# Whole kernel: fused cross-attention plus top-1 routed expert FFN, with hand-placed semaphores across five engines

A Trainium2 kernel in raw Bass, reviewed for correctness before it was run.

## The reference

~~~python
import numpy as np
import jax
import jax.numpy as jnp
def _softmax(x, axis=-1):
    return jax.nn.softmax(x, axis=axis)
def _gelu(x):
    return jax.nn.gelu(x, approximate=True)
def _silu(x):
    return jax.nn.silu(x)
def _sigmoid(x):
    return jax.nn.sigmoid(x)
def _layernorm(x, axis=-1, eps=1e-05):
    m = jnp.mean(x, axis=axis, keepdims=True)
    v = jnp.var(x, axis=axis, keepdims=True)
    return (x - m) / jnp.sqrt(v + eps)
def _scatter_add(tgt, idx, src, axis=0):
    return tgt.at[idx].add(src)
def _segment_sum(src, seg, n):
    return jax.ops.segment_sum(src, seg, n)
kernel_name = 'mk_xattn_ffn_d1_seqx_r4_37f202'
def setup_inputs(seed: int=0):
    np.random.seed(seed)
    _w = jnp.asarray
    def _rec_inputs():
        import jax
        import jax.numpy as jnp
        _rk = jax.random.key(seed)
        x = -0.0003929 + 0.9999 * jax.random.normal(jax.random.fold_in(_rk, 1), (8, 112, 256), jnp.float32)
        _lenS = 112 - jax.random.randint(jax.random.fold_in(_rk, 7), (8,), 0, max(1, 112 // 4) + 1, jnp.int32)
        _lenS2 = 375 - jax.random.randint(jax.random.fold_in(_rk, 8), (8,), 0, max(1, 375 // 4) + 1, jnp.int32)
        _ctx_1024P = jax.random.normal(jax.random.fold_in(_rk, 11), (8, 16, 256), jnp.float32)
        _ctx_1024c = jax.random.dirichlet(jax.random.fold_in(_rk, 511), 0.3 * jnp.ones((16,), jnp.float32), (8, 375))
        _ctx_1024t = jnp.einsum('bsk,bkd->bsd', _ctx_1024c, _ctx_1024P)
        _ctx_1024t = _ctx_1024t * jax.lax.rsqrt(jnp.mean(jnp.square(_ctx_1024t)) + 1e-12) * 0.953939
        ctx_1024 = 4.13588e-05 + 0.999923 * (_ctx_1024t + 0.3 * jax.random.normal(jax.random.fold_in(_rk, 611), (8, 375, 256), jnp.float32))
        return (x, ctx_1024)
    x, ctx_1024 = _rec_inputs()
    def _L0_xattn_setup():
        import jax, jax.numpy as jnp
        import numpy as np
        key = jax.random.key(seed)
        k1, k2 = jax.random.split(key)
        B, L, V, D = (8, 512, 256, 256)
        hidden_states = jax.random.normal(k1, (B, L, D), dtype=jnp.float32)
        visual_hidden_state = jax.random.normal(k2, (B, V, D), dtype=jnp.float32)
        return {'hidden_states': hidden_states, 'visual_hidden_state': visual_hidden_state}
    _L0_xattn_all = _L0_xattn_setup()
    _L0_xattn_in = {k: v for k, v in _L0_xattn_all.items() if k in ()}
    del _L0_xattn_all
    def _L0_ffn_setup():
        import jax, jax.numpy as jnp
        import numpy as np
        NUM_EXPERTS = 8
        N_EMBD = 256
        D_FF = 4 * N_EMBD
        B, S = (4, 512)
        key = jax.random.key(seed)
        ks = jax.random.split(key, 6)
        x = jax.random.normal(ks[0], (B, S, N_EMBD), dtype=jnp.float32)
        gate_w = jax.random.normal(ks[1], (N_EMBD, NUM_EXPERTS), dtype=jnp.float32) * 0.02
        w1 = jax.random.normal(ks[2], (NUM_EXPERTS, N_EMBD, D_FF), dtype=jnp.float32) * 0.02
        b1 = jnp.zeros((NUM_EXPERTS, D_FF), dtype=jnp.float32)
        w2 = jax.random.normal(ks[3], (NUM_EXPERTS, D_FF, N_EMBD), dtype=jnp.float32) * 0.02
        b2 = jnp.zeros((NUM_EXPERTS, N_EMBD), dtype=jnp.float32)
        return {'x': x, 'gate_w': gate_w, 'w1': w1, 'b1': b1, 'w2': w2, 'b2': b2}
    _L0_ffn_all = _L0_ffn_setup()
    _L0_ffn_in = {k: v for k, v in _L0_ffn_all.items() if k in ('gate_w', 'w1', 'b1', 'w2', 'b2')}
    del _L0_ffn_all
    return {'x': x, 'ctx_1024': ctx_1024, 'L0_ffn_gate_w': _L0_ffn_in['gate_w'], 'L0_ffn_w1': _L0_ffn_in['w1'], 'L0_ffn_b1': _L0_ffn_in['b1'], 'L0_ffn_w2': _L0_ffn_in['w2'], 'L0_ffn_b2': _L0_ffn_in['b2']}
def reference(x, ctx_1024, L0_ffn_gate_w, L0_ffn_w1, L0_ffn_b1, L0_ffn_w2, L0_ffn_b2):
    import jax
    import jax.numpy as jnp
    def _L0_xattn_ref(hidden_states, visual_hidden_state):
        import jax, jax.numpy as jnp
        import numpy as np
        scores = jnp.einsum('bld,bvd->blv', hidden_states, visual_hidden_state)
        probs = jax.nn.softmax(scores, axis=-1)
        return jnp.einsum('blv,bvd->bld', probs, visual_hidden_state)
    def _L0_ffn_ref(x, gate_w, w1, b1, w2, b2):
        import jax, jax.numpy as jnp
        import numpy as np
        NUM_EXPERTS = 8
        N_EMBD = 256
        D_FF = 4 * N_EMBD
        B, S = (4, 512)
        Bb, Ss, D = x.shape
        x_flat = x.reshape(-1, D)
        router_logits = x_flat @ gate_w
        router_probs = jax.nn.softmax(router_logits, axis=-1)
        expert_idx = jnp.argmax(router_probs, axis=-1)
        expert_w = jnp.take_along_axis(router_probs, expert_idx[:, None], axis=1)[:, 0]
        out = jnp.zeros_like(x_flat)
        for e in range(NUM_EXPERTS):
            h = jax.nn.gelu(x_flat @ w1[e] + b1[e], approximate=False)
            y = h @ w2[e] + b2[e]
            sel = expert_idx == e
            out = out + jnp.where(sel, expert_w, 0.0)[:, None] * y
        return out.reshape(Bb, Ss, D)
    x = x + _L0_xattn_ref(_layernorm(x, axis=-1), ctx_1024)
    x = x + _L0_ffn_ref(_layernorm(x, axis=-1), L0_ffn_gate_w, L0_ffn_w1, L0_ffn_b1, L0_ffn_w2, L0_ffn_b2)
    return x
_drawn_inputs = setup_inputs
def setup_inputs(seed=0):
    import zlib
    import numpy as np
    out = dict(_drawn_inputs(seed))
    spreads = {'L0_ffn_b1': (0.0, 0.8), 'L0_ffn_b2': (0.0, 0.678)}
    factors = {'L0_ffn_gate_w': 3.27, 'L0_ffn_w1': 4.435, 'L0_ffn_w2': 4.143}
    for name, (base, spread) in spreads.items():
        noise = np.random.default_rng([zlib.crc32(name.encode()), seed]).standard_normal(out[name].shape)
        drawn = base * np.exp(spread * noise) if base else spread * noise
        out[name] = jnp.asarray(drawn.astype(out[name].dtype))
    for name, factor in factors.items():
        out[name] = (out[name] * factor).astype(out[name].dtype)
    return out
~~~

## The kernel

A first version; none has passed the check yet.

The kernel runs layernorm, cross-attention over a 375-row context and a residual for each batch. It then routes all 896 tokens to one of eight experts in 128-row tiles. The attention part is software-pipelined over batches on PE, ACT, DVE and Pool, with the first trips peeled off the loops. The routing part builds a slot-to-token table with small matmuls, gathers rows from DRAM, runs both expert layers with weights resident in SBUF, and scatters the results to the output.

~~~python
from contextlib import ExitStack
import concourse.bass as bass
from concourse import mybir
F32 = mybir.dt.float32
F16 = mybir.dt.float16
BF16 = mybir.dt.bfloat16
I32 = mybir.dt.int32
ALU = mybir.AluOpType
ACT = mybir.ActivationFunctionType
AX = mybir.AxisListType.X
P = 128
EPS = 1e-5
BIAS_PARTS = 3
SPLIT = 3
ROW = 260
def xattn_moe(nc, x, ctx_in, gate_w, w1, b1, w2, b2, out):
    B, L, D = x.shape
    V = ctx_in.shape[1]
    NE, _, F = w1.shape
    DC, FC = D // P, F // P
    VP = V // SPLIT
    T = B * L
    NT = (T + NE * (P - 1)) // P
    PASS = 1024
    COLS = 512
    assert D == DC * P and F == FC * P and VP * SPLIT == V and T < PASS and L <= P
    table = nc.dram_tensor("token_table", [T, ROW], F32).ap()
    b1_rows = nc.dram_tensor("b1_rows", [BIAS_PARTS, NE * F], BF16).ap()
    b2_rows = nc.dram_tensor("b2_rows", [BIAS_PARTS, NE * D], BF16).ap()
    BR = BIAS_PARTS * NE
    BW = NE * (F + D) // P
    out_rows = out.rearrange("b l d -> (b l) d")
    with ExitStack() as stack:
        def sb(name, shape, dt=F32):
            return stack.enter_context(nc.sbuf_tensor(name, shape, dt))
        def ps(name, shape, dt=F32):
            return stack.enter_context(nc.psum_tensor(name, shape, dt))
        def sem(name):
            return stack.enter_context(nc.semaphore(name))
        w1_sb = sb("w1_sb", [P, NE, DC, F])
        w2_sb = sb("w2_sb", [P, NE, FC, D])
        gate_sb = sb("gate_sb", [P, DC, NE])
        bias_sb = sb("bias_sb", [BR, F + D], BF16)
        row_expert = sb("row_expert", [BR, 1], I32)
        pick1 = sb("pick1", [BR, P], BF16)
        pick2 = sb("pick2", [BR, P], BF16)
        bias_f32 = sb("bias_f32", [P, BW])
        bias_rest = sb("bias_rest", [P, 2, BW])
        bias_split = sb("bias_split", [P, BIAS_PARTS, BW], BF16)
        ident = sb("ident", [P, P])
        before = sb("before", [L, P], F16)
        ones16 = sb("ones16", [L, P], F16)
        slot_iota = sb("slot_iota", [L, P])
        tile_iota = sb("tile_iota", [L, NT])
        expert_iota = sb("expert_iota", [L, NE])
        full_tiles = sb("full_tiles", [P, B])
        token_no = sb("token_no", [L, B])
        zeros = sb("zeros", [P, NE])
        x_sb = sb("x_sb", [L, B, D])
        ctx_room = sb("ctx_room", [P, B * SPLIT * D])
        ctx_sb = ctx_room[0:VP, :].rearrange("p (b t d) -> p b t d", t=SPLIT, d=D)
        ctx_stage = sb("ctx_stage", [VP, SPLIT, D])
        ctxT = sb("ctxT", [P, DC, SPLIT * VP])
        stat1 = sb("stat1", [L, 6])
        mv1 = sb("mv1", [L, 2])
        rstd1 = sb("rstd1", [L, 1])
        var1 = sb("var1", [L, 1])
        var2 = sb("var2", [L, 1])
        mv2 = sb("mv2", [L, 2])
        power = sb("power", [L, 1])
        xn = sb("xn", [L, D])
        xnT = sb("xnT", [P, DC, L])
        nmax = sb("nmax", [L, 1])
        probs = sb("probs", [L, SPLIT * VP])
        prob_sum = sb("prob_sum", [L, 1])
        prob_rec = sb("prob_rec", [L, 1])
        probsT = sb("probsT", [VP, SPLIT, L])
        tok = sb("tok", [L, B, ROW])
        stat2 = sb("stat2", [L, 6])
        x2n = sb("x2n", [L, D])
        x2T = sb("x2T", [P, DC, L])
        logits = sb("logits", [L, B, NE])
        lmax = sb("lmax", [L, B])
        nlmax = sb("nlmax", [L, 1])
        lexp = sb("lexp", [L, NE])
        lsum = sb("lsum", [L, 1])
        is_max = sb("is_max", [L, B, NE])
        keyed = sb("keyed", [L, B, NE])
        key = sb("key", [L, B])
        chosen = sb("chosen", [L, B, NE], F16)
        more = sb("more", [P, NE, B])
        ntiles = sb("ntiles", [P, NE])
        tile_end = sb("tile_end", [P, NE])
        tile_start = sb("tile_start", [P, NE])
        place = sb("place", [L, B, NE])
        mine = sb("mine", [L, B, NE])
        pos = sb("pos", [L, B])
        pos_i = sb("pos_i", [L, B], I32)
        slot_i = sb("slot_i", [L, B], I32)
        tile_i = sb("tile_i", [L, B], I32)
        slot_hot = sb("slot_hot", [L, B, P], F16)
        tile_hot = sb("tile_hot", [L, B, NT])
        tile_tok = sb("tile_tok", [L, B, NT], F16)
        past = sb("past", [BR, NT, NE])
        tile_expert = sb("tile_expert", [BR, NT])
        tile_expert_c = sb("tile_expert_c", [BR, NT])
        tile_expert_i = sb("tile_expert_i", [1, NT], I32)
        slot_token = sb("slot_token", [P, NT], I32)
        GB = 2
        rows = [sb(f"rows{i}", [P, ROW]) for i in range(GB)]
        act = ctx_room[:, 0:F]
        actT = ctx_room[:, F:2 * F].rearrange("p (c s) -> p c s", s=P)
        xs = ctx_room[:, 2 * F:2 * F + D]
        xsT = ctx_room[:, 2 * F + D:2 * F + 2 * D].rearrange("p (c s) -> p c s", s=P)
        kept_x1 = ctx_room[:, 2 * F + 2 * D:2 * F + (2 + NT) * D].rearrange("p (j d) -> p j d", d=D)
        kept_weight = sb("kept_weight", [P, NT])
        gather_from = [sb(f"gather_from{i}", [P, 1], I32) for i in range(GB)]
        scatter_to = [sb(f"scatter_to{i}", [P, 1], I32) for i in range(GB)]
        res = [sb(f"res{i}", [P, D]) for i in range(GB)]
        bank = [ps(f"bank{i}", [P, COLS]) for i in range(4)]
        pair = [ps(f"pair{i}", [P, 2 * COLS]) for i in range(2)]
        VN = SPLIT * VP
        ctxT_ps = pair[0]
        scores_ps = bank[0][0:L, 0:VN]
        probsT_ps = bank[1][0:VP, 0:SPLIT * L]
        values_ps = bank[2][0:L, 0:D]
        xnT_ps = bank[3][:, 0:DC * L]
        x2T_ps = pair[1][:, 0:DC * L]
        logit_ps = pair[1][0:L, COLS:COLS + NE]
        rank_ps = bank[0][:, 0:(B + 1) * NE]
        token_ps = bank[1][:, 0:NT]
        hid_ps = pair[0]
        actT_ps = pair[1]
        y_ps = bank[2][:, 0:D]
        xsT_ps = bank[3][:, 0:DC * P]
        x_head, x_tail, ctx_head, ctx_tail = (sem(n) for n in ("x_head", "x_tail", "ctx_head", "ctx_tail"))
        gate_loaded, bias_loaded = sem("gate_loaded"), sem("bias_loaded")
        bias_stored, bias_back, bias_cut = sem("bias_stored"), sem("bias_back"), sem("bias_cut")
        weights_loaded = sem("weights_loaded")
        consts_pool, consts_dve = sem("consts_pool"), sem("consts_dve")
        (staged, xn_stat, xn_mv, xn_rstd, xn_ready, transposed, xnT_ready, ctxT_lo, ctxT_hi, scored, max_ready,
         exp_ready, probs_turned, probsT_ready, valued, rec_ready, x1_ready, x2_stat, x2_mv, x2_rstd, x2_ready,
         x2_turned, x2T_ready, routed, logits_ready, lmax_ready, lexp_ready, weight_ready, row_stored) = (
            sem(n) for n in ("staged", "xn_stat", "xn_mv", "xn_rstd", "xn_ready", "transposed", "xnT_ready",
                             "ctxT_lo", "ctxT_hi", "scored", "max_ready", "exp_ready", "probs_turned",
                             "probsT_ready", "valued", "rec_ready", "x1_ready", "x2_stat", "x2_mv", "x2_rstd",
                             "x2_ready", "x2_turned", "x2T_ready", "routed", "logits_ready", "lmax_ready",
                             "lexp_ready", "weight_ready", "row_stored"))
        route, chosen_ready, ranked, hot_ready, listed, slots_ready, experts_ready = (
            sem(n) for n in ("route", "chosen_ready", "ranked", "hot_ready", "listed", "slots_ready",
                             "experts_ready"))
        (gathered0, gathered1, xs_ready, xs_turned, xsT_ready, hidden0, hidden1, gelu0, gelu1, act_turned0, act_turned1,
         actT_lo, actT_hi, projected, res_ready, scattered0, scattered1, rows_clear) = (
            sem(n) for n in ("gathered0", "gathered1", "xs_ready", "xs_turned", "xsT_ready", "hidden0", "hidden1", "gelu0",
                             "gelu1", "act_turned0", "act_turned1", "actT_lo", "actT_hi", "projected", "res_ready",
                             "scattered0", "scattered1", "rows_clear"))
        xn_var, x2_var, power_set = sem("xn_var"), sem("x2_var"), sem("power_set")
        indices_ready = sem("indices_ready")
        gathered, scattered = (gathered0, gathered1), (scattered0, scattered1)
        spare = {}
        def after_wait(engine):
            if engine not in spare:
                spare[engine] = engine.alloc_register(f"spare{len(spare)}")
                engine.reg_mov(spare[engine], 0)
            engine.reg_add(spare[engine], spare[engine], 1)
        block = stack.enter_context(nc.Block())
        @block.sync
        def _(sp):
            HEAD = 2
            MAIN = VP - VP % 16
            by_part = ctx_in.rearrange("b (p t) d -> p b t d", t=SPLIT)
            x_v = x.rearrange("b l d -> l b d")
            sp.dma_start(x_sb[:, 0:HEAD, :], x_v[:, 0:HEAD, :]).then_inc(x_head, 16)
            for lo, hi, loaded in ((0, HEAD, ctx_head), (HEAD, B, ctx_tail)):
                sp.dma_start(ctx_sb[0:MAIN, lo:hi], by_part[0:MAIN, lo:hi]).then_inc(loaded, 16)
                sp.dma_start(ctx_sb[MAIN:VP, lo:hi], by_part[MAIN:VP, lo:hi]).then_inc(loaded, 16)
                if lo == 0:
                    sp.dma_start(x_sb[:, HEAD:B, :], x_v[:, HEAD:B, :]).then_inc(x_tail, 16)
            sp.dma_start(gate_sb[:], gate_w.rearrange("(c p) e -> p c e", p=P)).then_inc(gate_loaded, 16)
            with sp.Fori(0, NE) as e:
                sp.dma_start(w1_sb[:, e], w1[e].rearrange("(c p) f -> p c f", p=P)).then_inc(weights_loaded, 16)
                sp.dma_start(w2_sb[:, e], w2[e].rearrange("(c p) d -> p c d", p=P)).then_inc(weights_loaded, 16)
        @block.gpsimd
        def _(pool):
            pool.dma_start(bias_f32[:, 0:NE * F // P], b1.rearrange("e f -> (e f)").rearrange("(p n) -> p n", p=P)
                           ).then_inc(bias_loaded, 16)
            pool.dma_start(bias_f32[:, NE * F // P:BW], b2.rearrange("e f -> (e f)").rearrange("(p n) -> p n", p=P)
                           ).then_inc(bias_loaded, 16)
            pool.memset(ident[:], 0.0).then_inc(consts_pool, 1)
            pool.memset(before[:], 1.0).then_inc(consts_pool, 1)
            pool.wait_ge(consts_pool, 2)
            pool.affine_select(out=ident[:], in_=ident[:], compare_op=ALU.not_equal, fill=1.0, base=0,
                               pattern=[[-1, P]], channel_multiplier=1).then_inc(consts_pool, 1)
            def stage(b):
                pool.tensor_copy(ctx_stage[:], ctx_sb[:, b]).then_inc(staged, 1)
            def inverse_std1(b):
                pool.wait_ge(xn_var, b + 1)
                pool.tensor_tensor(rstd1[:], var1[:], power[:], ALU.pow).then_inc(xn_rstd, 1)
            def inverse_std2(b):
                pool.wait_ge(x2_var, b + 1)
                pool.tensor_copy(tok[:, b, D:D + 1], mv2[:, 0:1])
                pool.tensor_tensor(tok[:, b, D + 1:D + 2], var2[:], power[:], ALU.pow).then_inc(x2_rstd, 1)
            pool.wait_ge(power_set, 1)
            inverse_std1(0)
            pool.wait_ge(ctx_head, 32)
            stage(0)
            inverse_std1(1)
            pool.affine_select(out=before[:], in_=before[:], compare_op=ALU.is_gt, fill=0.0, base=0,
                               pattern=[[1, P]], channel_multiplier=-1).then_inc(consts_pool, 1)
            pool.memset(ones16[:], 1.0).then_inc(consts_pool, 1)
            pool.iota(row_expert[:], [[0, 1]], base=0, channel_multiplier=1).then_inc(consts_pool, 1)
            pool.iota(slot_iota[:], [[1, P]], base=0, channel_multiplier=0,
                      allow_small_or_imprecise_dtypes=True).then_inc(consts_pool, 1)
            pool.iota(tile_iota[:], [[1, NT]], base=0, channel_multiplier=0,
                      allow_small_or_imprecise_dtypes=True).then_inc(consts_pool, 1)
            pool.iota(expert_iota[:], [[1, NE]], base=-NE, channel_multiplier=0,
                      allow_small_or_imprecise_dtypes=True).then_inc(consts_pool, 1)
            pool.iota(full_tiles[:], [[P, B]], base=0, channel_multiplier=0,
                      allow_small_or_imprecise_dtypes=True).then_inc(consts_pool, 1)
            pool.iota(token_no[:], [[L, B]], base=-PASS, channel_multiplier=1,
                      allow_small_or_imprecise_dtypes=True).then_inc(consts_pool, 1)
            pool.memset(zeros[:], 0.0).then_inc(consts_pool, 1)
            for i in range(GB):
                pool.memset(rows[i][:], 0.0).then_inc(rows_clear, 1)
            pool.wait_ge(transposed, 1)
            stage(1)
            inverse_std1(2)
            pool.wait_ge(ctx_tail, 32)
            pool.wait_ge(transposed, 2)
            stage(2)
            inverse_std2(0)
            pool.wait_ge(bias_cut, 3)
            pool.dma_start(b1_rows.rearrange("t (p n) -> p t n", p=P), bias_split[:, :, 0:NE * F // P]
                           ).then_inc(bias_stored, 16)
            pool.dma_start(b2_rows.rearrange("t (p n) -> p t n", p=P), bias_split[:, :, NE * F // P:BW]
                           ).then_inc(bias_stored, 16)
            def store(b):
                pool.wait_ge(weight_ready, b + 1)
                pool.dma_start(table[bass.ts(b, L), :], tok[:, b, :]).then_inc(row_stored, 16)
            with pool.Fori(1, B - 2) as b:
                pool.wait_ge(transposed, b + 2)
                stage(b + 2)
                inverse_std1(b + 2)
                inverse_std2(b)
                store(b - 1)
            pool.wait_ge(bias_stored, 32)
            pool.dma_start(bias_sb[:, 0:F], b1_rows.rearrange("t (e f) -> (t e) f", f=F)).then_inc(bias_back, 16)
            pool.dma_start(bias_sb[:, F:F + D], b2_rows.rearrange("t (e f) -> (t e) f", f=D)).then_inc(bias_back, 16)
            inverse_std2(B - 2)
            store(B - 3)
            inverse_std2(B - 1)
            store(B - 2)
            store(B - 1)
            pool.wait_ge(row_stored, 16 * B)
            pool.wait_ge(slots_ready, 1)
            def indices(to, j):
                pool.tensor_copy(to[:], slot_token[:, bass.ds(j, 1)]).then_inc(indices_ready, 1)
            def gather(j, k, turn):
                if not (isinstance(turn, int) and turn == 0):
                    pool.wait_ge(gathered[k], 16 * turn)
                    pool.wait_ge(xs_ready, j - 1)
                indices(gather_from[k], j)
                pool.wait_ge(indices_ready, count_of(j))
                after_wait(pool)
                pool.indirect_dma_start(out=rows[k][:], out_offset=None, in_=table,
                                        in_offset=bass.IndirectOffsetOnAxis(ap=gather_from[k][:], axis=0),
                                        bounds_check=T - 1, oob_is_err=False).then_inc(gathered[k], 16)
            def scatter(j, k, turn, made):
                if not (isinstance(turn, int) and turn == 0):
                    pool.wait_ge(scattered[k], 16 * turn)
                indices(scatter_to[k], j)
                pool.wait_ge(indices_ready, made)
                pool.wait_ge(res_ready, j + 1)
                after_wait(pool)
                pool.indirect_dma_start(out=out_rows, in_=res[k][:], in_offset=None,
                                        out_offset=bass.IndirectOffsetOnAxis(ap=scatter_to[k][:], axis=0),
                                        bounds_check=T - 1, oob_is_err=False).then_inc(scattered[k], 16)
            AHEAD = 6
            assert AHEAD % GB == 0 and NT % GB == 0
            def count_of(j):
                return j + 1 if isinstance(j, int) and j < AHEAD else 2 * j - AHEAD + 2
            pool.wait_ge(rows_clear, GB)
            for j in range(AHEAD):
                gather(j, j % GB, j // GB)
            with pool.Fori(0, (NT - AHEAD) // GB) as i:
                for k in range(GB):
                    scatter(GB * i + k, k, i, AHEAD + 2 * (GB * i + k) + 1)
                    gather(GB * i + k + AHEAD, k, i + AHEAD // GB)
            for j in range(NT - AHEAD, NT):
                scatter(j, j % GB, j // GB, NT + j + 1)
            for k in range(GB):
                pool.wait_ge(scattered[k], 16 * (NT // GB))
        @block.tensor
        def _(pe):
            def turn(b):
                pe.wait_ge(staged, b + 1)
                for c in range(DC):
                    for t in range(SPLIT):
                        pe.transpose(ctxT_ps[:, c * COLS + t * VP:c * COLS + (t + 1) * VP],
                                     ctx_stage[:, t, bass.ts(c, P)], ident[0:VP, 0:VP])
                pe.wait_ge(xn_ready, b + 1)
                for c in range(DC):
                    last = pe.transpose(xnT_ps[:, bass.ts(c, L)], xn[:, bass.ts(c, P)], ident[0:L, 0:L])
                last.then_inc(transposed, 1)
            def score(b):
                pe.wait_ge(xnT_ready, b + 1)
                pe.wait_ge(ctxT_lo, b + 1)
                pe.wait_ge(ctxT_hi, b + 1)
                for c in range(DC):
                    last = pe.matmul(scores_ps, xnT[:, c, :], ctxT[:, c, :], start=(c == 0), stop=(c == DC - 1))
                last.then_inc(scored, 1)
            def turn_probs(b):
                pe.wait_ge(exp_ready, b + 1)
                for t in range(SPLIT):
                    last = pe.transpose(probsT_ps[:, bass.ts(t, L)], probs[:, bass.ts(t, VP)], ident[0:L, 0:L])
                last.then_inc(probs_turned, 1)
            def value(b):
                pe.wait_ge(probsT_ready, b + 1)
                for t in range(SPLIT):
                    last = pe.matmul(values_ps, probsT[:, t, :], ctx_sb[:, b, t, :],
                                     start=(t == 0), stop=(t == SPLIT - 1))
                last.then_inc(valued, 1)
            def turn_x2(b):
                pe.wait_ge(x2_ready, b + 1)
                for c in range(DC):
                    last = pe.transpose(x2T_ps[:, bass.ts(c, L)], x2n[:, bass.ts(c, P)], ident[0:L, 0:L])
                last.then_inc(x2_turned, 1)
            def router(b):
                pe.wait_ge(x2T_ready, b + 1)
                for c in range(DC):
                    last = pe.matmul(logit_ps, x2T[:, c, :], gate_sb[:, c, :], start=(c == 0), stop=(c == DC - 1))
                last.then_inc(routed, 1)
            pe.wait_ge(consts_pool, 3)
            turn(0)
            score(0)
            turn(1)
            turn_probs(0)
            score(1)
            value(0)
            pe.wait_ge(gate_loaded, 16)
            with pe.Fori(1, B - 1) as b:
                turn(b + 1)
                turn_probs(b)
                score(b + 1)
                turn_x2(b - 1)
                value(b)
                router(b - 1)
            turn_probs(B - 1)
            turn_x2(B - 2)
            value(B - 1)
            router(B - 2)
            turn_x2(B - 1)
            router(B - 1)
            pe.wait_ge(chosen_ready, 1)
            pe.wait_ge(consts_pool, 12)
            flat = chosen[:].rearrange("p b e -> p (b e)")
            pe.matmul(rank_ps[:, 0:B * NE], before[:], flat, start=True, stop=False, skip_group_check=True)
            for s in range(1, B + 1):
                last = pe.matmul(rank_ps[:, s * NE:(B + 1) * NE], ones16[:], flat[:, 0:(B + 1 - s) * NE],
                                 start=False, stop=(s == B), skip_group_check=True)
            last.then_inc(ranked, 1)
            pe.wait_ge(hot_ready, 1)
            for b in range(B):
                last = pe.matmul(token_ps, slot_hot[:, b, :], tile_tok[:, b, :], start=(b == 0), stop=(b == B - 1))
            last.then_inc(listed, 1)
            pe.wait_ge(bias_back, 32)
            pe.wait_ge(experts_ready, 2)
            pe.wait_ge(weights_loaded, 2 * 16 * NE)
            def turn_xs(j):
                pe.wait_ge(xs_ready, j + 1)
                for c in range(DC):
                    last = pe.transpose(xsT_ps[:, bass.ts(c, P)], xs[:, bass.ts(c, P)], ident[:])
                last.then_inc(xs_turned, 1)
            def layer1(j):
                e = pe.value_load(tile_expert_i[0:1, j:j + 1] if isinstance(j, int)
                                  else tile_expert_i[0:1, bass.ds(j, 1)], min_val=0, max_val=NE - 1)
                pe.wait_ge(xsT_ready, j + 1)
                for h, done in ((0, hidden0), (1, hidden1)):
                    cols = bass.ts(h, COLS)
                    pe.matmul(hid_ps[:, cols], pick1[:], bias_sb[:, cols], start=True, stop=False)
                    for c in range(DC):
                        last = pe.matmul(hid_ps[:, cols], xsT[:, c, :], w1_sb[:, e, c, cols], start=False,
                                         stop=(c == DC - 1))
                    last.then_inc(done, 1)
            def turn_act(j):
                half = FC // 2
                for c in range(FC):
                    if c == 0:
                        pe.wait_ge(gelu0, j + 1)
                    if c == half:
                        pe.wait_ge(gelu1, j + 1)
                    last = pe.transpose(actT_ps[:, bass.ts(c, P)], act[:, bass.ts(c, P)], ident[:])
                    if c == half - 1:
                        last.then_inc(act_turned0, 1)
                last.then_inc(act_turned1, 1)
            def layer2(j):
                e = pe.value_load(tile_expert_i[0:1, j:j + 1] if isinstance(j, int)
                                  else tile_expert_i[0:1, bass.ds(j, 1)], min_val=0, max_val=NE - 1)
                pe.wait_ge(actT_lo, j + 1)
                pe.matmul(y_ps, pick2[:], bias_sb[:, F:F + D], start=True, stop=False)
                for c in range(FC):
                    if c == FC // 2:
                        pe.wait_ge(actT_hi, j + 1)
                    last = pe.matmul(y_ps, actT[:, c, :], w2_sb[:, e, c, :], start=False, stop=(c == FC - 1))
                last.then_inc(projected, 1)
            turn_xs(0)
            layer1(0)
            turn_xs(1)
            turn_act(0)
            layer1(1)
            turn_xs(2)
            with pe.Fori(1, NT - 2) as j:
                layer2(j - 1)
                turn_act(j)
                layer1(j + 1)
                turn_xs(j + 2)
            layer2(NT - 3)
            turn_act(NT - 2)
            layer1(NT - 1)
            layer2(NT - 2)
            turn_act(NT - 1)
            layer2(NT - 1)
        @block.scalar
        def _(sc):
            def ctx_half(b):
                sc.wait_ge(transposed, b + 1)
                sc.activation(ctxT[:, 0, :], ctxT_ps[:, 0:VN], ACT.Copy).then_inc(ctxT_lo, 1)
            def exps(b):
                sc.wait_ge(max_ready, b + 1)
                sc.activation(probs[:], scores_ps, ACT.Exp, bias=nmax[:], scale=1.0,
                              accum_out=prob_sum[:]).then_inc(exp_ready, 1)
            def probs_back(b):
                sc.wait_ge(probs_turned, b + 1)
                sc.activation(probsT[:].rearrange("p t l -> p (t l)"), probsT_ps, ACT.Copy).then_inc(probsT_ready, 1)
            def logit_exps(b):
                sc.wait_ge(lmax_ready, b + 1)
                sc.activation(lexp[:], logits[:, b, :], ACT.Exp, bias=nlmax[:], scale=1.0,
                              accum_out=lsum[:]).then_inc(lexp_ready, 1)
            ctx_half(0)
            exps(0)
            ctx_half(1)
            probs_back(0)
            exps(1)
            with sc.Fori(1, B - 1) as b:
                ctx_half(b + 1)
                probs_back(b)
                sc.wait_ge(rec_ready, b + 1)
                exps(b + 1)
                logit_exps(b - 1)
            probs_back(B - 1)
            logit_exps(B - 2)
            logit_exps(B - 1)
            def gelus(j):
                sc.wait_ge(hidden0, j + 1)
                sc.activation(act[:, 0:COLS], hid_ps[:, 0:COLS], ACT.Gelu).then_inc(gelu0, 1)
                sc.wait_ge(hidden1, j + 1)
                sc.activation(act[:, COLS:F], hid_ps[:, COLS:F], ACT.Gelu).then_inc(gelu1, 1)
            def act_back(j):
                sc.wait_ge(act_turned1, j + 1)
                sc.activation(actT[:, FC // 2:FC, :].rearrange("p c s -> p (c s)"), actT_ps[:, COLS:F],
                              ACT.Copy).then_inc(actT_hi, 1)
            gelus(0)
            with sc.Fori(0, NT - 1) as j:
                act_back(j)
                gelus(j + 1)
            act_back(NT - 1)
        @block.vector
        def _(dve):
            dve.memset(power[:], -0.5).then_inc(power_set, 1)
            dve.wait_ge(x_head, 16)
            def normalise(b):
                dve.bn_stats(stat1[:], x_sb[:, b, :]).then_inc(xn_stat, 1)
                dve.wait_ge(xn_stat, b + 1)
                after_wait(dve)
                dve.bn_aggr(mv1[:], stat1[:]).then_inc(xn_mv, 1)
                dve.wait_ge(xn_mv, b + 1)
                dve.tensor_scalar(var1[:], mv1[:, 1:2], EPS, None, ALU.add).then_inc(xn_var, 1)
                dve.wait_ge(xn_rstd, b + 1)
                if not (isinstance(b, int) and b == 0):
                    dve.wait_ge(transposed, b)
                dve.tensor_scalar(xn[:], x_sb[:, b, :], mv1[:, 0:1], rstd1[:, 0:1], ALU.subtract,
                                  ALU.mult).then_inc(xn_ready, 1)
            def inputs_back(b):
                dve.wait_ge(transposed, b + 1)
                dve.tensor_copy(xnT[:].rearrange("p c l -> p (c l)"), xnT_ps).then_inc(xnT_ready, 1)
                dve.tensor_copy(ctxT[:, 1, :], ctxT_ps[:, COLS:COLS + VN]).then_inc(ctxT_hi, 1)
            def score_max(b):
                dve.wait_ge(scored, b + 1)
                dve.tensor_reduce(nmax[:], scores_ps, AX, ALU.max, negate=True).then_inc(max_ready, 1)
            def residual(b):
                dve.wait_ge(exp_ready, b + 1)
                dve.reciprocal(prob_rec[:], prob_sum[:]).then_inc(rec_ready, 1)
                dve.wait_ge(rec_ready, b + 1)
                dve.wait_ge(valued, b + 1)
                dve.scalar_tensor_tensor(out=tok[:, b, 0:D], in0=values_ps, scalar=prob_rec[:, 0:1],
                                         in1=x_sb[:, b, :], op0=ALU.mult, op1=ALU.add).then_inc(x1_ready, 1)
                dve.wait_ge(x1_ready, b + 1)
                after_wait(dve)
                dve.bn_stats(stat2[:], tok[:, b, 0:D]).then_inc(x2_stat, 1)
                dve.wait_ge(x2_stat, b + 1)
                after_wait(dve)
                dve.bn_aggr(mv2[:], stat2[:]).then_inc(x2_mv, 1)
                dve.wait_ge(x2_mv, b + 1)
                dve.tensor_scalar(var2[:], mv2[:, 1:2], EPS, None, ALU.add).then_inc(x2_var, 1)
                dve.wait_ge(x2_rstd, b + 1)
                dve.tensor_scalar(x2n[:], tok[:, b, 0:D], mv2[:, 0:1], tok[:, b, D + 1:D + 2], ALU.subtract,
                                  ALU.mult).then_inc(x2_ready, 1)
            def x2_back(b):
                dve.wait_ge(x2_turned, b + 1)
                dve.tensor_copy(x2T[:].rearrange("p c l -> p (c l)"), x2T_ps).then_inc(x2T_ready, 1)
            def logits_back(b):
                dve.wait_ge(routed, b + 1)
                dve.tensor_copy(logits[:, b, :], logit_ps).then_inc(logits_ready, 1)
                dve.tensor_reduce(lmax[:, b:b + 1] if isinstance(b, int) else lmax[:, bass.ds(b, 1)], logit_ps, AX,
                                  ALU.max).then_inc(logits_ready, 1)
                dve.tensor_reduce(nlmax[:], logit_ps, AX, ALU.max, negate=True).then_inc(lmax_ready, 1)
            def weight(b):
                dve.wait_ge(lexp_ready, b + 1)
                dve.reciprocal(tok[:, b, D + 2:D + 3], lsum[:]).then_inc(weight_ready, 1)
            dve.memset(tok[:, :, D + 3:ROW], 0.0).then_inc(consts_dve, 1)
            normalise(0)
            inputs_back(0)
            normalise(1)
            score_max(0)
            dve.wait_ge(bias_loaded, 32)
            dve.tensor_copy(bias_split[:, 0, :], bias_f32[:]).then_inc(bias_cut, 1)
            inputs_back(1)
            dve.wait_ge(x_tail, 16)
            normalise(2)
            score_max(1)
            dve.wait_ge(bias_cut, 1)
            dve.tensor_tensor(bias_rest[:, 0, :], bias_f32[:], bias_split[:, 0, :], ALU.subtract).then_inc(consts_dve, 1)
            residual(0)
            dve.wait_ge(consts_dve, 2)
            dve.tensor_copy(bias_split[:, 1, :], bias_rest[:, 0, :]).then_inc(bias_cut, 1)
            dve.wait_ge(bias_cut, 2)
            dve.tensor_tensor(bias_rest[:, 1, :], bias_rest[:, 0, :], bias_split[:, 1, :],
                              ALU.subtract).then_inc(consts_dve, 1)
            dve.wait_ge(consts_dve, 3)
            dve.tensor_copy(bias_split[:, 2, :], bias_rest[:, 1, :]).then_inc(bias_cut, 1)
            dve.wait_ge(consts_pool, 12)
            dve.tensor_scalar(row_expert[:], row_expert[:], NE - 1, None, ALU.bitwise_and).then_inc(bias_cut, 1)
            with dve.Fori(1, B - 2) as b:
                inputs_back(b + 1)
                normalise(b + 2)
                score_max(b + 1)
                x2_back(b - 1)
                residual(b)
                logits_back(b - 1)
                weight(b - 1)
            inputs_back(B - 1)
            score_max(B - 1)
            x2_back(B - 3)
            residual(B - 2)
            logits_back(B - 3)
            weight(B - 3)
            x2_back(B - 2)
            residual(B - 1)
            logits_back(B - 2)
            weight(B - 2)
            x2_back(B - 1)
            logits_back(B - 1)
            steps = 0
            def result(ins):
                nonlocal steps
                steps += 1
                ins.then_inc(route, 1)
                return steps
            def over(ap, n):
                return ap.unsqueeze(2).to_broadcast([ap.shape[0], ap.shape[1], n])
            def under(ap, n):
                return ap.unsqueeze(1).to_broadcast([ap.shape[0], n, ap.shape[1]])
            dve.wait_ge(consts_pool, 12)
            dve.wait_ge(logits_ready, 2 * B)
            s = result(dve.tensor_tensor(is_max[:], logits[:], over(lmax[:], NE), ALU.is_ge))
            weight(B - 1)
            dve.wait_ge(route, s)
            s = result(dve.tensor_tensor(keyed[:], is_max[:], under(expert_iota[:], B), ALU.mult))
            dve.wait_ge(route, s)
            s = result(dve.tensor_reduce(key[:], keyed[:], AX, ALU.min))
            dve.wait_ge(route, s)
            dve.tensor_tensor(chosen[:], under(expert_iota[:], B), over(key[:], NE), ALU.is_equal).then_inc(chosen_ready, 1)
            dve.wait_ge(ranked, 1)
            s = result(dve.tensor_tensor(more[:], over(rank_ps[:, B * NE:(B + 1) * NE], B), under(full_tiles[:], NE),
                                         ALU.is_gt))
            dve.wait_ge(route, s)
            s = result(dve.tensor_reduce(ntiles[:], more[:], AX, ALU.add))
            dve.wait_ge(route, s)
            s = result(dve.tensor_tensor_scan(tile_end[:], ntiles[:], zeros[:], 0.0, ALU.add, ALU.add))
            dve.wait_ge(route, s)
            s = result(dve.tensor_tensor(tile_start[:], tile_end[:], ntiles[:], ALU.subtract))
            dve.wait_ge(route, s)
            s = result(dve.scalar_tensor_tensor(out=place[:], in0=under(tile_start[0:L, :], B), scalar=float(P),
                                                in1=rank_ps[0:L, 0:B * NE].rearrange("p (b e) -> p b e", e=NE),
                                                op0=ALU.mult, op1=ALU.add))
            dve.wait_ge(route, s)
            dve.wait_ge(chosen_ready, 1)
            s = result(dve.tensor_tensor(mine[:], place[:], chosen[:], ALU.mult))
            dve.wait_ge(route, s)
            s = result(dve.tensor_reduce(pos[:], mine[:], AX, ALU.add))
            dve.wait_ge(route, s)
            s = result(dve.tensor_copy(pos_i[:], pos[:]))
            dve.wait_ge(route, s)
            result(dve.tensor_scalar(tile_i[:], pos_i[:], 7, None, ALU.logical_shift_right))
            s = result(dve.tensor_scalar(slot_i[:], pos_i[:], P - 1, None, ALU.bitwise_and))
            dve.wait_ge(route, s)
            s = result(dve.tensor_tensor(tile_hot[:], under(tile_iota[:], B), over(tile_i[:], NT), ALU.is_equal))
            result(dve.tensor_tensor(slot_hot[:], under(slot_iota[:], B), over(slot_i[:], P), ALU.is_equal))
            dve.wait_ge(route, s + 1)
            dve.tensor_tensor(tile_tok[:], tile_hot[:], over(token_no[:], NT), ALU.mult).then_inc(hot_ready, 1)
            s = result(dve.tensor_tensor(past[:], over(tile_iota[0:BR, :], NE), under(tile_end[0:BR, :], NT), ALU.is_ge))
            dve.wait_ge(route, s)
            s = result(dve.tensor_reduce(tile_expert[:], past[:], AX, ALU.add))
            dve.wait_ge(route, s)
            dve.tensor_scalar(tile_expert_c[:], tile_expert[:], float(NE - 1), None, ALU.min).then_inc(experts_ready, 1)
            dve.tensor_scalar(tile_expert_i[:], tile_expert[0:1, :], float(NE - 1), None, ALU.min).then_inc(experts_ready, 1)
            dve.wait_ge(bias_cut, 4)
            dve.wait_ge(listed, 1)
            dve.tensor_scalar(slot_token[:], token_ps, float(PASS), None, ALU.add).then_inc(slots_ready, 1)
            def pick(rows_of, j):
                dve.tensor_scalar(rows_of[:], row_expert[:].to_broadcast([BR, P]), tile_expert_c[:, bass.ds(j, 1)], None,
                                  ALU.is_equal)
            dve.wait_ge(experts_ready, 2)
            def tile_in(j, k, turn):
                dve.wait_ge(gathered[k], 16 * turn + 16)
                dve.tensor_copy(kept_x1[:, bass.ds(j, 1), :].rearrange("p a d -> p (a d)"), rows[k][:, 0:D])
                dve.tensor_copy(kept_weight[:, bass.ds(j, 1)], rows[k][:, D + 2:D + 3])
                if not (isinstance(j, int) and j == 0):
                    dve.wait_ge(xs_turned, j)
                dve.tensor_scalar(xs, rows[k][:, 0:D], rows[k][:, D:D + 1], rows[k][:, D + 1:D + 2],
                                  ALU.subtract, ALU.mult).then_inc(xs_ready, 1)
            def xs_back(j):
                dve.wait_ge(xs_turned, j + 1)
                if not (isinstance(j, int) and j == 0):
                    dve.wait_ge(hidden1, j)
                pick(pick1, j)
                dve.tensor_copy(xsT.rearrange("p c s -> p (c s)"), xsT_ps).then_inc(xsT_ready, 1)
            def act_back(j):
                dve.wait_ge(act_turned0, j + 1)
                pick(pick2, j)
                dve.tensor_copy(actT[:, 0:FC // 2, :].rearrange("p c s -> p (c s)"), actT_ps[:, 0:COLS]
                                ).then_inc(actT_lo, 1)
            def result_out(j, k, turn):
                dve.wait_ge(projected, j + 1)
                if not (isinstance(turn, int) and turn == 0):
                    dve.wait_ge(scattered[k], 16 * turn)
                dve.scalar_tensor_tensor(out=res[k][:], in0=y_ps, scalar=kept_weight[:, bass.ds(j, 1)],
                                         in1=kept_x1[:, bass.ds(j, 1), :].rearrange("p a d -> p (a d)"),
                                         op0=ALU.mult, op1=ALU.add).then_inc(res_ready, 1)
            tile_in(0, 0, 0)
            xs_back(0)
            tile_in(1, 1, 0)
            xs_back(1)
            tile_in(2, 0, 1)
            act_back(0)
            xs_back(2)
            tile_in(3, 1, 1)
            with dve.Fori(0, (NT - 4) // GB) as i:
                for k in range(GB):
                    result_out(GB * i + k, k, i)
                    act_back(GB * i + k + 1)
                    xs_back(GB * i + k + 3)
                    tile_in(GB * i + k + 4, k, i + 2)
            result_out(NT - 4, 0, NT // GB - 2)
            act_back(NT - 3)
            xs_back(NT - 1)
            result_out(NT - 3, 1, NT // GB - 2)
            act_back(NT - 2)
            result_out(NT - 2, 0, NT // GB - 1)
            act_back(NT - 1)
            result_out(NT - 1, 1, NT // GB - 1)
_INS = ['x', 'ctx_1024', 'L0_ffn_gate_w', 'L0_ffn_w1', 'L0_ffn_b1', 'L0_ffn_w2', 'L0_ffn_b2']
def kernel(**inputs):
    import numpy as _np
    import concourse.bacc as _bacc
    from concourse.bass_utils import run_bass_kernel_spmd as _run
    nc = _bacc.Bacc("TRN2", target_bir_lowering=False, num_devices=1)
    arrays, args = {}, []
    for name in _INS:
        a = _np.ascontiguousarray(inputs[name])
        arrays[f"in_{name}_dram"] = a
        args.append(nc.dram_tensor(f"in_{name}_dram", a.shape, mybir.dt.from_np(a.dtype), kind="ExternalInput").ap())
    shape = arrays["in_x_dram"].shape
    args.append(nc.dram_tensor("out_0_dram", shape, F32, kind="ExternalOutput").ap())
    xattn_moe(nc, *args)
    r = _run(nc, [arrays], core_ids=[0])
    return r.results[0]["out_0_dram"]
~~~

## The check

The check is the build for the chip, then a run in the instruction-level simulator with its race detector on. The run must end, and the outputs must be finite and agree with the reference within bounds. The ways it can end:

A. it passes
B. a data race: two accesses to the same memory (SBUF, PSUM or DRAM) that nothing orders, a PSUM bank conflict among them
C. a semaphore race: a wait that different increments can meet, or an increment or clear that is not ordered with a wait and can change what the wait sees
D. deadlock or hang: instructions wait on each other for ever, whether the build finds the cycle, the simulator stops, or the run times out
E. NaN or inf turns up in an output or on the way
F. wrong values: finite, but they differ from the reference by more than the check allows
G. a read of memory that was never written or still holds another tile's data, or an access out of bounds
H. the build refuses the kernel: no space, an operand or instruction that the hardware rules do not allow, or a check of the builder such as low-precision accumulation
I. the chip stops the program with an error

## The review, before the run

Numbers: B=8, L=112, VP=125, T=896, NT=14, BR=24.

**Space.** SBUF comes to about 200 KB per partition, of which the weights take 128 KiB. That is under the roughly 208 KiB that the Trainium skill's SBUF page gives as usable. Four single banks and two pairs fill PSUM's eight banks exactly. `kept_x1` ends at column 6144, the width of `ctx_room`. About 70 semaphores are used.

**Attention, PSUM.**
- `ctxT_ps`: `turn(b+1)` follows `score(b)`, which waited on `ctxT_lo` and `ctxT_hi`. ACT and DVE read different banks of the pair. Safe.
- `scores_ps`: `score(b+1)` follows `turn_probs(b)`, which waits for `exp_ready`. Safe.
- `values_ps`: `value(b)` follows `turn_x2(b-1)`, which needs `x2_ready`. Safe.
- `logit_ps`: `router(b)` needs `x2T_ready`, raised after `logits_back(b-1)` in DVE order. Safe.

**Attention, SBUF.**
- `ctx_stage`, `xn`, `xnT`, `probsT`, `x2n`, `x2T`, `mv2` and `lsum` each have a wait, or a chain through PE, before they are overwritten.
- `probs`: `exps(b+1)` follows `probs_back(b)`, which waits on `probs_turned`. Safe.
- `nmax`: `score_max(1)` needs `scored` 2, which comes after `exp_ready` 1. Safe.

**`prob_sum`, least trust.** There is one `[L, 1]` buffer. ACT writes it through `accum_out=prob_sum[:]`, and DVE reads it in `dve.reciprocal(prob_rec[:], prob_sum[:])`.
- In the ACT loop, `sc.wait_ge(rec_ready, b + 1)` stands before `exps(b + 1)`, so trips 2 to 7 are protected.
- The peeled part is `ctx_half(0)`, `exps(0)`, `ctx_half(1)`, `probs_back(0)`, `exps(1)`, with no `rec_ready` wait.
- `exps(1)` therefore waits only for `max_ready` 2, plus `transposed` 2 through `ctx_half(1)` and `probs_turned` 1 through `probs_back(0)`.
- On DVE, `score_max(1)` raises `max_ready` to 2 before the `bias_rest` subtraction and `residual(0)`. The reciprocal of batch 0's sum comes after the increment that releases batch 1's exponentials.
- `residual(0)` waits for `exp_ready` ≥ 1, which does not hold back `exps(1)`. `rec_ready` 1 is awaited only by DVE at that point.

The batch 0 read and the batch 1 write of `prob_sum` are therefore unordered. Timing probably hides it: the accumulator is likely written at the end of a 375-column activation, while DVE has one 80-column op before the reciprocal. The two still overlap in flight, and a race detector should report them.

**Routing.**
- `consts_pool` reaches 12, as awaited.
- The first rank matmul's start clears the whole bank, so columns 64 to 71 overwrite on first touch.
- `token_no` spans -1024 to -129, exact in F16. Empty slots become 1024 and fail the bounds check.
- DVE chains wait on `route` between dependent steps.

**Expert phase.**
- `indices_ready`: gathers 0 to 5 give 1 to 6, scatter j gives 7+2j, gather j+6 gives 8+2j, and the tail starts at 23 = NT+8+1. These match.
- `rows[k]`: a gather waits for `xs_ready` j-1. `res[k]`: DVE waits for `scattered[k]` 16·turn. One gather and one scatter per semaphore are in flight.
- `xs`, `xsT`, `act`, `actT`, `pick1`, `pick2`, `hid_ps`, `actT_ps` and `y_ps` are all ordered by `xs_turned`, `hidden1`, `act_turned*`, `gelu1` or `actT_*`.
- `kept_x1` over old `ctx_sb`: DVE has already waited for `valued` 8.
- Two scatters into `out_rows` may overlap in time, but their real rows are disjoint.
- The loops cover tiles 0 to 13 on PE, ACT, DVE and Pool, and no wait cycle was found.

**Numerics and reads.** fp32 matmuls, a three-way bf16 bias split and max subtraction are sound. All 260 columns of `tok` are written. `rows` is cleared before the first gather, so skipped rows stay finite.

Chances: A 14%, B 68%, C 2%, D 3%, E 1%, F 4%, G 2%, H 5%, I 1%.

Forecast: B

## The result

The version failed with a data race.

~~~text
RaceCondition: Single-core race (core 0)
WRITE(prob_sum) without proper synchronization with prior op READ(prob_sum) which is DVE instruction #23, but this WRITE is only synchronized with DVE instructions through #21.
Prior Instruction I-1146 : DVE Reciprocal wait:S[exp_ready]>=1 out=[dt.float32@prob_rec_set:[[1, 112], [1, 1]]] in=[dt.float32@prob_sum_set:[[1, 112], [1, 1]]]  update:S[rec_ready]++1
Current Instruction I-1040 : ACT Activation wait:S[max_ready]>=2 out=[dt.float32@probs_set:[[375, 112], [1, 375]], dt.float32@prob_sum_set:[[1, 112], [1, 1]]] in=[dt.float32@bank0_set:[[512, 112], [1, 375]], dt.float32@nmax_set:[[1, 112], [1, 1]], 1, 0] func=ActivationFunctionType.Exp  update:S[exp_ready]++1
~~~

## The repair

A later version passed the same check. Against the failing version:

~~~diff
--- before.py
+++ after.py
@@ -157,12 +157,8 @@
         xn_var, x2_var, power_set = sem("xn_var"), sem("x2_var"), sem("power_set")
         indices_ready = sem("indices_ready")
         gathered, scattered = (gathered0, gathered1), (scattered0, scattered1)
-        spare = {}
         def after_wait(engine):
-            if engine not in spare:
-                spare[engine] = engine.alloc_register(f"spare{len(spare)}")
-                engine.reg_mov(spare[engine], 0)
-            engine.reg_add(spare[engine], spare[engine], 1)
+            engine.nop(nofuse=True)
         block = stack.enter_context(nc.Block())
         @block.sync
         def _(sp):
@@ -426,6 +422,8 @@
                 sc.wait_ge(transposed, b + 1)
                 sc.activation(ctxT[:, 0, :], ctxT_ps[:, 0:VN], ACT.Copy).then_inc(ctxT_lo, 1)
             def exps(b):
+                if not (isinstance(b, int) and b == 0):
+                    sc.wait_ge(rec_ready, b)
                 sc.wait_ge(max_ready, b + 1)
                 sc.activation(probs[:], scores_ps, ACT.Exp, bias=nmax[:], scale=1.0,
                               accum_out=prob_sum[:]).then_inc(exp_ready, 1)
@@ -433,6 +431,8 @@
                 sc.wait_ge(probs_turned, b + 1)
                 sc.activation(probsT[:].rearrange("p t l -> p (t l)"), probsT_ps, ACT.Copy).then_inc(probsT_ready, 1)
             def logit_exps(b):
+                if not (isinstance(b, int) and b == 0):
+                    sc.wait_ge(weight_ready, b)
                 sc.wait_ge(lmax_ready, b + 1)
                 sc.activation(lexp[:], logits[:, b, :], ACT.Exp, bias=nlmax[:], scale=1.0,
                               accum_out=lsum[:]).then_inc(lexp_ready, 1)
@@ -444,7 +444,6 @@
             with sc.Fori(1, B - 1) as b:
                 ctx_half(b + 1)
                 probs_back(b)
-                sc.wait_ge(rec_ready, b + 1)
                 exps(b + 1)
                 logit_exps(b - 1)
             probs_back(B - 1)
@@ -487,9 +486,10 @@
             def score_max(b):
                 dve.wait_ge(scored, b + 1)
                 dve.tensor_reduce(nmax[:], scores_ps, AX, ALU.max, negate=True).then_inc(max_ready, 1)
-            def residual(b):
+            def reciprocal_sum(b):
                 dve.wait_ge(exp_ready, b + 1)
                 dve.reciprocal(prob_rec[:], prob_sum[:]).then_inc(rec_ready, 1)
+            def residual(b):
                 dve.wait_ge(rec_ready, b + 1)
                 dve.wait_ge(valued, b + 1)
                 dve.scalar_tensor_tensor(out=tok[:, b, 0:D], in0=values_ps, scalar=prob_rec[:, 0:1],
@@ -527,6 +527,7 @@
             inputs_back(1)
             dve.wait_ge(x_tail, 16)
             normalise(2)
+            reciprocal_sum(0)
             score_max(1)
             dve.wait_ge(bias_cut, 1)
             dve.tensor_tensor(bias_rest[:, 0, :], bias_f32[:], bias_split[:, 0, :], ALU.subtract).then_inc(consts_dve, 1)
@@ -543,18 +544,21 @@
             with dve.Fori(1, B - 2) as b:
                 inputs_back(b + 1)
                 normalise(b + 2)
+                reciprocal_sum(b)
                 score_max(b + 1)
                 x2_back(b - 1)
                 residual(b)
                 logits_back(b - 1)
                 weight(b - 1)
             inputs_back(B - 1)
+            reciprocal_sum(B - 2)
             score_max(B - 1)
             x2_back(B - 3)
             residual(B - 2)
             logits_back(B - 3)
             weight(B - 3)
             x2_back(B - 2)
+            reciprocal_sum(B - 1)
             residual(B - 1)
             logits_back(B - 2)
             weight(B - 2)
~~~

## Which parts matter

Each of these was run through the same check:

- only the part of the repair at lines 160 to 165 (from `spare = {}`) of the failing version: failed with a data race, as before
- only the part of the repair at lines 429 to 436 (from `sc.wait_ge(max_ready, b + 1)`) of the failing version: passed the check
- only the part of the repair at lines 447 to 447 (from `sc.wait_ge(rec_ready, b + 1)`) of the failing version: failed with a data race, as before
- only the part of the repair at lines 490 to 530 (from `def residual(b):`) of the failing version: deadlocked ("DeadlockException: Deadlock detected! / simulate(): machine quiescent with 11 timeline(s) still parked — deadlock: /   core 0 I-1055: parked on SemWait { wait: SyncWait { sync_type: semaphore, id: 127, ant_name: Some("rec_ready"), wait_mode: sem_ge_reg, wait_value: None, wait_reg: Some("Activation_tmp_1050") }, receive_overhead_ns: 4 }")

## Why

**The fault.** `prob_sum` is one `[L, 1]` buffer that every batch reuses. ACT writes it in `exps` through `accum_out=prob_sum[:]`. DVE reads it in `residual` with `dve.reciprocal(prob_rec[:], prob_sum[:])`.

Before ACT writes the next batch's sum, that read must have happened. In the ACT loop, `sc.wait_ge(rec_ready, b + 1)` ensures this before `exps(b + 1)`. The loop starts at `b` = 1, so it protects `exps(2)` onward. The peeled call `exps(1)` stands before the loop and has no such wait.

**The message, counted.** Count the DVE instructions from 1, leaving out waits and register operations:
- The two memsets are #1 and #2.
- `normalise(0)` is #3 to #6, and `inputs_back(0)` is #7 and #8.
- `normalise(1)` is #9 to #12, and `score_max(0)` is #13.
- The first `bias_split` copy is #14, and `inputs_back(1)` is #15 and #16.
- `normalise(2)` is #17 to #20.
- `score_max(1)` is #21, the `bias_rest` subtraction is #22, and the reciprocal of `residual(0)` is #23.

The reported write has `wait:S[max_ready]>=2`, which is `exps(1)`. Its wait is met by #21, hence "only synchronized with DVE instructions through #21". The read is #23, two instructions later. Its own wait, `exp_ready>=1`, is met by `exps(0)` and holds nothing back on ACT. Nothing orders the read of batch 0's sum before the write of batch 1's.

**What removes it.** The part at lines 429 to 436 passed alone. It adds two waits. The one that matches the report is `sc.wait_ge(rec_ready, b)` inside `exps`. The reciprocal itself raises `rec_ready`, so for `exps(1)` the wait means that batch 0's sum has been read. This is a cure. It adds no cycle: the reciprocal of `residual(0)` waits for `exp_ready` 1, from `exps(0)`, and the DVE work before it needs nothing from ACT later than `ctx_half(1)`; both stand before `exps(1)` on ACT.

The other wait in that part, `sc.wait_ge(weight_ready, b)`, guards `lsum`. By the code it looks redundant: `weight(b-1)` precedes `logits_back(b)` on DVE, and `logits_back(b)` raises the `lmax_ready` that `logit_exps(b)` awaits. The two waits were not run apart.

**What does not remove it.**
- Lines 160 to 165, `nop` in place of register adds, failed alone with a data race as before.
- Removing the loop's own `rec_ready` wait (line 447) failed alone. It only tidies up once `exps` waits for itself.
- Lines 490 to 530 alone deadlocked. That part takes the reciprocal out of `residual` but calls only `reciprocal_sum(0)`; the other calls sit in a later part. On ACT, trip `b` = 1 reaches the loop's `rec_ready` wait for 2 after `exps(1)`. On DVE, trip `b` = 1 reaches `residual(1)`, which begins by waiting for the same 2. No instruction is left to raise the count past 1, so both park. The message names the ACT wait; its value is in a register, so the 2 comes from the code.

**Not settled.** The complete DVE move, with all its `reciprocal_sum` calls, was not run without the ACT waits. By program order it would also put the read before the `max_ready` increment. The one-line `rec_ready` wait alone was not run either. Nothing shows a wrong value: the tool reports the read as the prior operation.

## On a chip

Yes, it could do harm: the Trainium skill's overview page calls unsynchronised access by two engines to the same memory a real hazard, and here batch 0's attention could be divided by batch 1's sums. In the usual case the read probably wins, because only one 80-column DVE operation stands before it. That operation has two SBUF inputs, though, and by the skill's SBUF page a Pool instruction that reads SBUF, such as the `stage` copy, can block it entirely; this is inferred from the pages and the code, not run.

## The review in hindsight

The forecast was right, and the cause it named is the reported one. The deciding step was to read the peeled calls apart from the loop: "The peeled part is `ctx_half(0)`, `exps(0)`, `ctx_half(1)`, `probs_back(0)`, `exps(1)`, with no `rec_ready` wait." It then placed `score_max(1)` ahead of `residual(0)` on DVE, which is exactly the gap between #21 and #23 in the message.

One step was weaker. "Timing probably hides it" rested on column counts and on a guess of when the accumulator is written, and did not consider that the `bias_rest` subtraction shares an SBUF port with Pool, whose `stage` copies run in the same part of the program. The letter did not depend on it. The phrase "trips 2 to 7" means batches: the loop's `b` runs from 1 to 6 and calls `exps(2)` to `exps(7)`.

## What to carry to other kernels

When a pipelined loop has peeled first trips, check each reuse guard in the peeled code as well as in the body; a wait placed beside the call in the loop does not travel with the function. Putting the guard inside the helper, skipped only while the buffer has no earlier use, makes every call carry it; the awaited count still has to be checked. An increment by a compute instruction says nothing about instructions later on the same engine, so find where the last read of the old data stands relative to that increment. When an increment moves into a new helper, move every call: a half-applied split left a semaphore that nothing raised past 1.
